# A change to a kernel

A Trainium2 kernel in raw Bass for eight cores. Each change is traced through the code before it is run; then its result is given, and at the end why.

## The inputs

The reference program's inputs, by name, type and shape, before any split over the cores:

~~~text
x: float32 [4, 256, 128]
ctx_1024: float32 [4, 512, 128]
L0_attn_wq: float32 [128, 8, 128]
L0_attn_wk: float32 [128, 8, 128]
L0_attn_wv: float32 [128, 8, 128]
L0_attn_wo: float32 [8, 128, 128]
L0_xattn_cos: float32 [512, 32]
L0_xattn_sin: float32 [512, 32]
L0_xattn_ln_lat_g: float32 [128]
L0_xattn_ln_lat_b: float32 [128]
L0_xattn_ln_ctx_g: float32 [128]
L0_xattn_ln_ctx_b: float32 [128]
L0_xattn_Wq: float32 [128, 1024]
L0_xattn_Wkv: float32 [128, 2048]
L0_xattn_Wo: float32 [1024, 128]
L0_xattn_bo: float32 [128]
L0_ffn_ln1_w: float32 [128]
L0_ffn_ln1_b: float32 [128]
L0_ffn_ln2_w: float32 [128]
L0_ffn_ln2_b: float32 [128]
L0_ffn_Wqkv: float32 [128, 384]
L0_ffn_bqkv: float32 [384]
L0_ffn_Wo: float32 [128, 128]
L0_ffn_bo: float32 [128]
L0_ffn_gate_W: float32 [128, 8]
L0_ffn_fc1_w: float32 [8, 512, 128]
L0_ffn_fc1_b: float32 [8, 512]
L0_ffn_fc2_w: float32 [8, 128, 512]
L0_ffn_fc2_b: float32 [8, 128]
~~~

## The kernel

This version passes the check below. Parts that the changes do not touch are left out, as marked.

~~~python
from collections import namedtuple
from contextlib import ExitStack
import numpy as np
import concourse.bass as bass
from concourse import mybir
F32 = mybir.dt.float32
F32R = mybir.dt.float32r
BF16 = mybir.dt.bfloat16
U32 = mybir.dt.uint32
ALU = mybir.AluOpType
ACT = mybir.ActivationFunctionType
AX = mybir.AxisListType
CORES = 8
P = 128
D = 128
B, S = 4, 256
NT = S // P
SC = 512
# ... lines 19 to 25 stand in the diff
FT = FF // P
EPS = 1e-5
MASKED = -1e30
CLIP_LO, CLIP_HI = float(np.exp(np.float32(-11.0))), float(np.exp(np.float32(11.0)))
C_ID, C_MASK, C_IOTA, C_LOW = 0, P, 3 * P, 3 * P + E
# ... lines 31 to 37 left out
def wait(eng, sem, n):
    if n > 0:
        eng.wait_ge(sem, n)
# ... lines 41 to 43 left out
def build(nc, ctx, a, out):
    def sb(name, shape, dt=F32):
        return ctx.enter_context(nc.sbuf_tensor(name, shape, dt))
    def sem(name):
        return ctx.enter_context(nc.semaphore(name))
    def sems(text):
        return [sem(n) for n in text.split()]
    PS = ctx.enter_context(nc.psum_tensor("PS", [P, 8, 512], F32))
    def bank(i):
        return PS[:, i, :]
    def mm3(pe, o, w_hi, w_lo, m_hi, m_lo, start=True, stop=True):
        pe.matmul(o, w_hi, m_hi, start=start, stop=False)
        pe.matmul(o, w_hi, m_lo, start=False, stop=False)
        return pe.matmul(o, w_lo, m_hi, start=False, stop=stop)
    def keep_clock(pe, n, o):
        for _ in range(n):
            pe.matmul(o, idle[:, 0:P], idle[:], start=True, stop=True)
    idle = sb("idle", [P, 512], BF16)
    const = sb("const", [P, N_CONST])
    ident = const[:, C_ID:C_ID + P]
# ... lines 64 to 83 left out
    cT_hi, cT_lo = sb("cT_hi", [P, SC], F32R), sb("cT_lo", [P, SC], F32R)
    lT = sb("lT", [P, S])
# ... lines 86 to 92 left out
    experts = arena_a[:, 0:E * N_EXP].rearrange("p (e n) -> p e n", e=E)
    aw_hi, aw_lo = sb("aw_hi", [P, AH * 256], F32R), sb("aw_lo", [P, AH * 256], F32R)
# ... lines 95 to 126 stand in the diff
    fmx, fden, frd = (sb(n, [P, 2, 4]) for n in ("fmx", "fden", "frd"))
# ... lines 128 to 141 left out
    in_const, in_xT, in_rope, in_ctx, in_vec, in_xtok, in_cs = sems(
# ... lines 143 to 149 left out
        return Norm(*(sem(f"{name}_{s}") for s in ("raw", "stats", "eps", "rstd", "out")),
                    sb(f"{name}_stat", [P, n, 6]), sb(f"{name}_mv", [P, n, 2]),
                    sb(f"{name}_r", [P, n]), n)
# ... lines 153 to 184 left out
    def ln2_rstd(pool, ln, i):
        pool.wait_ge(ln.eps, i + 1)
        pool.tensor_tensor(ln.r[:, i, :], ln.v[:, i, :], half[:, 0:NT], ALU.pow).then_inc(ln.rstd, 1)
    def ln2_apply(dve, ln, i, src, dst, tiles, done):
        dve.wait_ge(ln.rstd, i + 1)
        for t in range(tiles):
            dve.tensor_scalar(dst[:, t, :], src[:, t, :], ln.mv[:, t, 0:1], ln.r[:, i, t:t + 1],
                              ALU.subtract, ALU.mult).then_inc(done, 1)
    p_warm, p_mask, p_xT, p_idle, p_half, p_zero = sems("p_warm p_mask p_xT p_idle p_half p_zero")
    a_whi, a_wlo, a_whi2, a_wlo2, a_W, a_wvhi, a_wvlo, a_V, a_vsb = sems(
        "a_whi a_wlo a_whi2 a_wlo2 a_W a_wvhi a_wvlo a_V a_vsb")
    a_qk, a_rot, a_sum, a_S, a_max, a_exp, a_rden, a_prob, a_PT, a_pT, a_PV = sems(
# ... lines 197 to 204 stand in the diff
        "f_wq f_qb f_lb f_T f_act f_QK f_V f_hid f_std f_zero f_vsb m2_x2b")
    g_S, g_max, g_exp, g_rd, g_prob, g_PT, g_pTa, g_pTv, g_O, g_oT, g_Y = sems(
        "g_S g_max g_exp g_rd g_prob g_PT g_pTa g_pTv g_O g_oT g_Y")
# ... lines 208 to 237 stand in the diff
    AW_PARTS = [(0, 256), (256, 512), (512, 1024), (1024, 1536), (1536, 2048)]
# ... lines 239 to 242 left out
    with nc.Block() as block:
        @block.sync
        def _(sp):
            sp.dma_start(xT[:], a["xT"]).then_inc(in_xT, 16)
            def aw_part(c):
                sp.dma_start(aw[:, c * 512:(c + 1) * 512], a["a_w"][c]).then_inc(in_aw[c], 16)
            def xw_part(c):
                cs = slice(c * 512, c * 512 + 512)
                sp.dma_start(xw[:, cs], a["x_w"][:, cs]).then_inc(in_xw[c], 16)
            def wvo_part(g):
                sp.dma_start(awvo[:, g], a["a_wvo"][g]).then_inc(in_wvo[g], 16)
            aw_part(0)
            sp.dma_start(a_rope, a["a_rope"]).then_inc(in_rope, 16)
            aw_part(1)
            sp.dma_start(ctx_tok[:], a["ctx_tok"]).then_inc(in_ctx, 16)
            wvo_part(0)
# ... lines 259 to 268 stand in the diff
            sp.dma_start(x_tok[:], a["x_tok"]).then_inc(in_xtok, 16)
            sp.dma_start(rows[:], a["rows"]).then_inc(in_late, 16)
            sp.dma_start(x_wo[:], a["x_wo"]).then_inc(in_late, 16)
# ... lines 272 to 276 left out
            sp.wait_ge(a_PV, AH)
# ... lines 278 to 281 left out
            sp.wait_ge(out_done, 16)
# ... lines 283 to 301 stand in the diff
                for j in range(4):
# ... lines 303 to 306 left out
            keep_clock(pe, IDLE_START, bank(YB))
            for k in range(AH + 4):
                for u in ((0, 1) if k == 0 else (k + 1,)):
                    if u < AH:
# ... lines 311 to 313 left out
                        for j in range(2):
                            ws = slice(u * 256 + j * P, u * 256 + j * P + P)
# ... lines 316 to 347 left out
                if 0 <= u < AH:
# ... lines 349 to 355 left out
                    pe.matmul(s[:, S:3 * P], q[:, P:S], kk[:, P:S], start=False, stop=True,
                              skip_group_check=True).then_inc(a_S, 1)
                if k == 1:
                    pe.wait_ge(ln_c.out, CT)
                    for t in range(CT):
                        last = pe.transpose(PS[:, CB, t * P:(t + 1) * P], ctx_tok[:, t, :], ident)
                    last.then_inc(c_T, 1)
# ... lines 363 to 463 stand in the diff
                pe.wait_ge(ln_2.out, t + 1)
                last = pe.transpose(PS[:, TB, t * P:(t + 1) * P], norm[:, t, :], ident)
            last.then_inc(f_T, 1)
            keep_clock(pe, IDLE_T, bank(QK_BANK[0]))
# ... lines 468 to 473 left out
            def group_scores(g, p):
                pe.wait_ge(f_std, g + 1)
                wait(pe, g_exp, 4 * (g - 1) + 2 * p + 2)
                for hh in (2 * p, 2 * p + 1):
                    pe.matmul(PS[:, SB + hh, 0:S], ident16[:], mask16[:, 0:2, :], start=True, stop=False,
                              skip_group_check=True)
# ... lines 480 to 531 left out
            HB, EB, GB, TB, BB = 0, (2, 3, 7), 4, 5, 6
# ... lines 533 to 564 left out
        def _(act):
# ... lines 566 to 569 left out
            def split_aw(c):
                cs = slice(*AW_PARTS[c])
                act.wait_ge(in_aw[max(c - 1, 0)], 16)
                act.copy(aw_hi[:, cs], aw[:, cs]).then_inc(a_whi2, 1)
            act.wait_ge(in_const, 16)
            act.copy(ident16[:], ident).then_inc(p_mask, 1)
            for j in (0, 2):
                last = act.copy(mask16[:, j:j + 2, :].rearrange("p a b -> p (a b)"),
# ... lines 578 to 590 stand in the diff
                act.copy(wvo_hi[:], bank(WV)).then_inc(a_wvhi, 1)
            split_aw(2)
            act.wait_ge(c_neg, 1)
            for t in range(CT):
                act.activation(ctx_tok[:, t, :], ctx_tok[:, t, :], ACT.Identity, bias=c_mean[:, t:t + 1])\
                   .then_inc(c_sub, 1)
            for k in range(AH + 3):
# ... lines 598 to 618 left out
                if k == 0:
                    act.wait_ge(ln_c.rstd, 1)
                    act.wait_ge(p_zero, 1)
                    for t in range(CT):
                        act.wait_ge(c_sub, t + 1)
                        act.activation(ctx_tok[:, t, :], ctx_tok[:, t, :], ACT.Identity, bias=zero[:],
                                       scale=ln_c.r[:, t:t + 1]).then_inc(ln_c.out, 1)
                if k == 1:
                    act.wait_ge(c_T, 1)
                    act.wait_ge(in_vec, 16)
                    act.activation(cT[:], bank(CB), ACT.Identity, bias=vec[:, V_CTX + 1:V_CTX + 2],
                                   scale=vec[:, V_CTX:V_CTX + 1]).then_inc(c_act, 1)
                    act.wait_ge(c_act, 1)
                    act.copy(cT_hi[:], cT[:]).then_inc(c_hi, 1)
# ... lines 633 to 637 left out
                if c is not None:
# ... lines 639 to 680 stand in the diff
                           scale=vec[:, V_LN1:V_LN1 + 1]).then_inc(f_act, 1)
            def high(g):
                act.wait_ge(f_lb, 2)
                act.wait_ge(f_QK, g + 1)
                for j, cols in enumerate((slice(0, P), slice(P, 3 * P))):
                    act.activation(f_hi[:, g, cols], PS[:, QK_BANK[g], cols], ACT.Identity,
                                   bias=low_bias[:, j, g:g + 1], scale=const[:, C_LOW + j:C_LOW + j + 1])\
# ... lines 688 to 715 left out
            HB, TB = 0, 5
            act.wait_ge(d_T, 1)
            act.activation(nT[:], PS[:, TB, 0:P], ACT.Identity, bias=vec[:, V_LN2 + 1:V_LN2 + 2],
                           scale=vec[:, V_LN2:V_LN2 + 1]).then_inc(d_nT, 1)
# ... lines 720 to 729 left out
        def _(dve):
# ... lines 731 to 733 left out
            dve.tensor_tensor(xT_lo[:], xT[:], xT_hi[:].bitcast(F32), ALU.subtract).then_inc(p_xT, 1)
            def low_aw(c):
                cs = slice(*AW_PARTS[c])
                dve.tensor_tensor(aw_lo[:, cs], aw[:, cs], aw_hi[:, cs].bitcast(F32), ALU.subtract)\
                   .then_inc(a_wlo, 1)
            for c in range(2):
                cs = slice(*AW_PARTS[c])
                dve.wait_ge(in_aw[0], 16)
                dve.tensor_copy(aw_hi[:, cs], aw[:, cs]).then_inc(a_whi, 1)
# ... lines 743 to 763 stand in the diff
                    dve.wait_ge(a_S, u + 1)
                    s = bank(SB + u % 2)
                    dve.tensor_reduce(nmax[:, u % 2, 0:1], s[:, 0:S], AX.X, ALU.max, negate=True)
                    dve.tensor_reduce(nmax[:, u % 2, 1:2], s[:, S:3 * P], AX.X, ALU.max, negate=True)\
                       .then_inc(a_max, 1)
                u = k
                if u < AH:
                    dve.wait_ge(a_qk, u + 1)
                    dve.wait_ge(in_rope, 16)
                    wait(dve, a_S, u - 1)
                    raw = bank(QK + u % 2)
# ... lines 775 to 777 left out
                    for r in range(2):
                        to, fr = slice(64 * r, 64 * r + 64), slice(64 - 64 * r, 128 - 64 * r)
# ... lines 780 to 782 left out
                    last.then_inc(a_rot, 1)
                if k == 0:
# ... lines 785 to 788 left out
                    dve.tensor_scalar(c_mean[:], ln_c.mv[:, :, 0], -1.0, None, ALU.mult).then_inc(c_neg, 1)
                if k == 2:
# ... lines 791 to 797 stand in the diff
                    dve.reciprocal(rden[:, u % 2, :], den[:, u % 2, :]).then_inc(a_rden, 1)
                    dve.wait_ge(a_rden, u + 1)
                    wait(dve, a_PT, u - 1)
                    for i in range(2):
                        cols = slice(S * i, S + P * i)
                        dve.tensor_scalar(prob[:, u % 2, cols], PS[:, SB + u % 2, cols], rden[:, u % 2, i:i + 1],
                                          None, ALU.mult).then_inc(a_prob, 1)
                if k in (1, 4):
# ... lines 806 to 812 stand in the diff
            for t in range(NT):
                dve.tensor_tensor(total[:, t, :], total[:, t, :], x_tok[:, t, :], ALU.add).then_inc(ln_1.sum, 1)
# ... lines 815 to 841 stand in the diff
                   .then_inc(ln_2.sum, 1)
            ln2_stats(dve, ln_2, resid)
            ln2_apply(dve, ln_2, 0, resid, norm, NT, ln_2.out)
            ln2_apply(dve, ln_2, 1, resid, x2, 1, ln_2.first)
            SB, PT, VB, YB = 3, 0, 2, 7
# ... lines 847 to 854 left out
            def group_max(g, p):
                hs = slice(2 * p, 2 * p + 2)
# ... lines 857 to 859 left out
            def group_norm(g, p):
                hs = slice(2 * p, 2 * p + 2)
# ... lines 862 to 868 left out
            def values():
                dve.wait_ge(f_V, 1)
                dve.wait_ge(f_zero, 1)
                dve.tensor_tensor(fv[:, :, :, 0:FD],
                                  PS[:, VB, 0:S].rearrange("p (t h d) -> p t h d", t=NT, d=FD),
                                  rows[:, 2, :].rearrange("p (h d) -> p h d", d=FD).unsqueeze(1)
                                  .to_broadcast([P, NT, FH, FD]), ALU.add).then_inc(f_vsb, 1)
# ... lines 876 to 903 left out
            GB, BB, EB = 4, 6, (2, 3, 7)
# ... lines 905 to 929 left out
            for e in range(E):
                dve.wait_ge(e_Y, e + 1)
                dve.wait_ge(e_acc, e + 1)
                dve.scalar_tensor_tensor(acc[:, 0, :], PS[:, EB[e % 3], 0:D], gates[:, e:e + 1], acc[:, 0, :],
                                         ALU.mult, ALU.add).then_inc(e_acc, 1)
# ... lines 935 to 938 left out
        def _(pool):
            def low_aw(c):
                cs = slice(*AW_PARTS[c])
# ... lines 942 to 974 stand in the diff
            pool.memset(euler[:], float(np.e))
            pool.memset(ones[:], 1.0).then_inc(x_ones, 1)
            pool.wait_ge(p_half, 1)
            for k in range(AH + 3):
                if k == 1:
                    ln_rstd(pool, ln_c)
                if k < AH:
# ... lines 982 to 991 stand in the diff
                    c = POOL_XW[k]
                    cs = slice(XW_CHUNKS[c], XW_CHUNKS[c] + 512)
                    pool.wait_ge(x_whi, c + 1)
# ... lines 995 to 1020 stand in the diff
            pool.tensor_scalar(qk_bias[:, 0, :], vec[:, V_BQ:V_BQ + FG], FD ** -0.5, None, ALU.mult).then_inc(f_qb, 1)
            pool.tensor_copy(qk_bias[:, 1, :], vec[:, V_BK:V_BK + FG]).then_inc(f_qb, 1)
            pool.wait_ge(f_qb, 2)
            for j in range(2):
                pool.tensor_scalar(low_bias[:, j, :], qk_bias[:, j, :], const[:, C_LOW + j:C_LOW + j + 1], None,
                                   ALU.mult).then_inc(f_lb, 1)
# ... lines 1027 to 1033 stand in the diff
            pool.wait_ge(ln_2.first, 1)
            pool.tensor_tensor(resid[:, 0, :], x2[:, 0, :], rows[:, 1, :], ALU.add).then_inc(m2_x2b, 1)
# ... lines 1036 to 1038 left out
            pool.tensor_tensor(res3[:], x2[:, 0, :], x3[:, 0, :], ALU.add).then_inc(d_res, 1)
            ln_rstd(pool, ln_o)
def constants(h):
# ... lines 1042 to 1046 left out
    part = np.arange(P) % 32 // FD
# ... lines 1048 to 1057 left out
def kernel(**x):
    import concourse.bacc as bacc
    from concourse.bass_utils import run_bass_kernel_spmd
    x = {k: np.asarray(v) for k, v in x.items()}
    def tiles(v):
# ... lines 1063 to 1068 stand in the diff
    bqk = np.broadcast_to(bqk, (2 * FG, 4, 4, FD)).reshape(2 * FG, P).T
    f_wo = np.zeros((4, 32, FG, D), np.float32)
    f_wo[:, :FD] = x["L0_ffn_Wo"].reshape(FG, 4, FD, D).transpose(1, 2, 0, 3)
    fc1 = x["L0_ffn_fc1_w"].transpose(0, 2, 1)
# ... lines 1073 to 1080 stand in the diff
                                         x["L0_ffn_ln2_w"], x["L0_ffn_ln2_b"]], 1), bqk], 1),
        "rows": np.broadcast_to(np.stack([x["L0_xattn_bo"], x["L0_ffn_bo"],
                                          x["L0_ffn_bqkv"][2 * D:]])[None], (P, 3, D)),
# ... lines 1084 to 1091 stand in the diff
        "gate_w": x["L0_ffn_gate_W"],
        "fc2_b": x["L0_ffn_fc2_b"],
        "experts": np.concatenate([fc1, fc2, fb1], 2),
    }
    shared = {k: np.ascontiguousarray(v) for k, v in shared.items()}
    maps = []
    for core in range(CORES):
        b, h = divmod(core, 2)
        const, rope = constants(h)
        xs = x["x"][b].reshape(NT, P, D)[[h, 1 - h]]
# ... lines 1102 to 1117 left out
~~~

## The check

Each version is built for the chip and then run in the instruction-level simulator with its race detector on. The run must end, and the outputs must be finite and agree with the reference within bounds. A version can fail by a data race, a semaphore race, a deadlock, NaN or inf, wrong values, a read of memory that it has not written, or a refusal by the build. The simulator fills memory that was never written with NaN and refuses most reads of bytes that still belong to an earlier tile.

## Change 1, to the kernel above

~~~diff
--- before.py
+++ after.py
@@ -19,7 +19,8 @@
 CT = SC // P
 AH = 8
 XH, XD = 16, 64
-XP = XH // 2
+XQ = XH // 4
+XS = 2 * XQ
 FH, FD = 16, 8
 FG = FH // 4
 E, FF = 8, 512
@@ -95,32 +96,30 @@
     wvo_hi, wvo_lo = sb("wvo_hi", [P, 512], F32R), sb("wvo_lo", [P, 512], F32R)
     v_sb = sb("v_sb", [P, NT, AH * D])
     nmax, den, rden = (sb(n, [P, 2, 2]) for n in ("nmax", "den", "rden"))
-    krot = sb("krot", [P, 2, CT, 512])
-    k_t2 = sb("k_t2", [P, 2, 512])
-    k_term = sb("k_term", [P, 512])
-    x_cos = sb("x_cos", [P, CT, XD // 2])
-    x_sin = sb("x_sin", [P, CT, XD // 2])
-    x_sin2 = sb("x_sin2", [P, CT, 2, XD // 2])
+    kT = sb("kT", [P, XQ, 2, SC])
+    k_t2 = sb("k_t2", [P, 2, SC])
+    x_cos = sb("x_cos", [P, SC])
+    x_sin = sb("x_sin", [P, SC])
     arena_x = sb("arena_x", [P, 16 * 256])
     xw = arena_x[:, 0:2048]
-    xp = arena_x[:].rearrange("p (b i t n) -> p b i t n", b=2, i=2, t=CT)
+    xp = arena_x[:].rearrange("p (b i c n) -> p b i c n", b=2, i=4, c=2)
     xw_hi, xw_lo = sb("xw_hi", [P, 2048], F32R), sb("xw_lo", [P, 2048], F32R)
     xwq = sb("xwq", [P, XH * XD])
-    xv = sb("xv", [P, CT, XP, 2, XD])
-    kS = sb("kS", [P, 2, SC])
-    qS = sb("qS", [P, 2, S])
-    ones = sb("ones", [P, XD])
-    xs2 = sb("xs2", [P, 2, 2, S])
-    xs1 = sb("xs1", [P, 2, 2, S])
+    xv = sb("xv", [P, CT, XH, 2, 32])
+    qS = sb("qS", [P, 2, 2 * S])
+    ones = sb("ones", [P, 32])
+    xs = sb("xs", [P, 2, 4, S])
+    xs_b = sb("xs_b", [P, 4, S])
+    k_term = xs[:, 1].rearrange("p (a i) n -> p a (i n)", a=2)
     xrd = sb("xrd", [P, S])
     OT = v_sb[:].rearrange("p t (u n) -> p (t u) n", n=S)
-    x_wo = sb("x_wo", [P, XP, D])
+    x_wo = sb("x_wo", [P, 2 * XQ, D])
     f_wqk = sb("f_wqk", [P, 2 * FG * P])
     f_wv = sb("f_wv", [P, D])
     f_wo = sb("f_wo", [P, FG, D])
     fT = sb("fT", [P, S])
     f_hi, f_st = sb("f_hi", [P, FG, 3 * P], F32R), sb("f_st", [P, FG, 3 * P], F32R)
-    fv = xv[:].rearrange("p t u i d -> p (t u i d)")[:, 0:NT * FH * 32]\
+    fv = xv[:].rearrange("p t h a d -> p (t h a d)")[:, 0:NT * FH * 32]\
         .rearrange("p (t h d) -> p t h d", t=NT, h=FH)
     fs = arena_x[:, 0:2048].rearrange("p (b h n) -> p b h n", b=2, h=4)
     fpT = arena_x[:, 2048:4096].rearrange("p (b j n) -> p b j n", b=2, j=8)
@@ -197,8 +196,8 @@
         "a_qk a_rot a_sum a_S a_max a_exp a_rden a_prob a_PT a_pT a_PV")
     c_neg, c_sub, c_T, c_act, c_hi, c_lo = sems("c_neg c_sub c_T c_act c_hi c_lo")
     l_T, l_act, l_res, m_x1b = sems("l_T l_act l_res m_x1b")
-    x_sinp, x_whi, x_wlo, x_ones, x_kv, x_kvout, x_t1, x_t2, x_pt, x_ksum, x_T, x_kT = sems(
-        "x_sinp x_whi x_wlo x_ones x_kv x_kvout x_t1 x_t2 x_pt x_ksum x_T x_kT")
+    x_whi, x_wlo, x_ones, x_kv, x_kvout, x_kprod, x_pt, x_ksum = sems(
+        "x_whi x_wlo x_ones x_kv x_kvout x_kprod x_pt x_ksum")
     x_Q, x_qT, x_S, x_exp, x_clip, x_s2, x_s1, x_O, x_D, x_rd, x_on, x_Y = sems(
         "x_Q x_qT x_S x_exp x_clip x_s2 x_s1 x_O x_D x_rd x_on x_Y")
     f_wq, f_qb, f_lb, f_T, f_act, f_QK, f_V, f_hid, f_std, f_zero, f_vsb, m2_x2b = sems(
@@ -208,30 +207,26 @@
     d_x3, d_res, d_T, d_nT, d_G, d_gl, d_top, d_ti, d_tf, d_w, d_e, d_one, d_g, d_gT, d_gTs, d_B = sems(
         "d_x3 d_res d_T d_nT d_G d_gl d_top d_ti d_tf d_w d_e d_one d_g d_gT d_gTs d_B")
     e_H, e_gelu, e_Y, e_acc = sems("e_H e_gelu e_Y e_acc")
-    KV = [("key", 0, 0), ("key", 0, 1), ("key", 0, 2), ("key", 0, 3), ("key", 1, 0), ("key", 1, 1),
-          ("key", 1, 2), ("key", 1, 3)] + [("value", n // CT, n % CT) for n in range(2 * CT)]
-    KV_BANK = [2] * 7 + [7, 0] * 3 + [7, 7, 7]
+    KV = [("key", 0, 0), ("key", 0, 1), ("key", 1, 0), ("key", 1, 1), ("value", 0, 0), ("value", 0, 1),
+          ("value", 0, 2), ("key", 2, 0), ("value", 0, 3), ("key", 2, 1), ("value", 1, 0), ("value", 1, 1),
+          ("key", 3, 0), ("value", 1, 2), ("key", 3, 1), ("value", 1, 3)]
+    KV_BANK = [2] * 7 + [7, 0, 1, 2, 0, 7, 0, 2, 0]
     KV_MID = {8: 6, 9: 8}
     KV_END = {2: 0, 3: 1, 4: 2, 5: 3, 6: 4, 7: 5, 8: 7, 9: 9, 10: 10}
     KV_NORM, KV_LATE = range(11, 15), range(15, 16)
+    KV_DVE = [j for j, (kind, n, _) in enumerate(KV) if kind == "key" and n >= 2]
+    KV_ACT = [j for j in range(len(KV)) if j not in KV_DVE]
     XK, XV = 0, 1024
     XW_CHUNKS = [XK, XK + 512, XV, XV + 512]
-    ROPE_DVE = [(0, 3), (1, 0), (1, 1)]
-    ROPE_POOL = [(0, 0), (0, 1), (0, 2), (1, 2), (1, 3)]
-    ROTATED = [(0, 0), (0, 1), (0, 2), (0, 3), (1, 0), (1, 2), (1, 1), (1, 3)]
-    POOL_ROPE = {4: ((0, 0), (0, 1)), 5: ((0, 2),), 6: ((1, 0), (1, 1)), 7: ((1, 2), (2, 0)), 8: ((2, 1), (2, 2))}
+    POOL_ROPE = {4: ((0, 0), (0, 1)), 5: ((0, 2),), 6: ((0, 3), (0, 4)), 7: ((0, 5), (1, 0)), 8: ((1, 1),),
+                 9: ((1, 2), (1, 3)), 10: ((1, 4), (1, 5))}
     POOL_XW = {1: 0, 3: 1, 5: 2, 8: 3}
-    def q_bank(u):
-        return 0 if u == 1 else 2
-    def sum_bank(u):
-        return 2 if u == XP - 1 else 7
-    def out_bank(u):
-        return 3 if u == XP - 1 else 7
-    def rotated(g, st):
-        return ROTATED.index((g, st)) + 1
-    def kv_column(j):
-        kind, g, _ = KV[j]
-        return (XK if kind == "key" else XV) + 512 * g
+    def out_bank(n):
+        return (7, 2)[n % 2]
+    def kv_columns(j):
+        kind, n, part = KV[j]
+        return slice(XK + 256 * n + P * part, XK + 256 * n + P * part + P) if kind == "key" else \
+            slice(XV + 512 * n, XV + 512 * n + 512)
     IDLE_START, IDLE_LN1, IDLE_LN2, IDLE_T, IDLE_S, IDLE_LN3 = 10, 4, 10, 3, 6, 8
     COPY_ACT = (0, 1)
     QK_BANK = (0, 1, 2, 7)
@@ -259,10 +254,10 @@
             xw_part(0)
             aw_part(2)
             xw_part(1)
+            aw_part(3)
+            wvo_part(1)
             sp.dma_start(x_cos[:], a["x_cos"]).then_inc(in_cs, 16)
             sp.dma_start(x_sin[:], a["x_sin"]).then_inc(in_cs, 16)
-            aw_part(3)
-            wvo_part(1)
             xw_part(2)
             xw_part(3)
             sp.dma_start(xwq[:], a["x_w"][:, 2048:3072]).then_inc(in_late, 16)
@@ -283,19 +278,27 @@
         @block.tensor
         def _(pe):
             QK, CB, SB, PT, YB, WV = 0, 2, 3, 5, 6, 7
+            def drained(j):
+                if j in KV_DVE:
+                    pe.wait_ge(x_kprod, KV_DVE.index(j) + 1)
+                else:
+                    pe.wait_ge(x_kvout, KV_ACT.index(j) + 1)
             def kv_tile(j):
                 pe.wait_ge(c_lo, 1)
-                pe.wait_ge(x_wlo, XW_CHUNKS.index(kv_column(j)) + 1)
+                ws = kv_columns(j)
+                pe.wait_ge(x_wlo, XW_CHUNKS.index(ws.start // 512 * 512) + 1)
                 earlier = [i for i in range(j) if KV_BANK[i] == KV_BANK[j]]
                 if earlier:
-                    pe.wait_ge(x_kvout, earlier[-1] + 1)
+                    drained(earlier[-1])
                 elif KV_BANK[j] == WV:
                     pe.wait_ge(a_vsb, 4)
-                elif KV_BANK[j] == QK:
-                    pe.wait_ge(a_rot, AH - 1)
-                t = slice(KV[j][2] * P, KV[j][2] * P + P)
-                ws = slice(kv_column(j), kv_column(j) + 512)
-                mm3(pe, bank(KV_BANK[j]), cT_hi[:, t], cT_lo[:, t], xw_hi[:, ws], xw_lo[:, ws]).then_inc(x_kv, 1)
+                elif KV_BANK[j] in (QK, QK + 1):
+                    pe.wait_ge(a_rot, AH - 1 + KV_BANK[j] - QK)
+                if KV[j][0] == "key":
+                    mm3(pe, bank(KV_BANK[j]), xw_hi[:, ws], xw_lo[:, ws], cT_hi[:], cT_lo[:]).then_inc(x_kv, 1)
+                else:
+                    t = slice(KV[j][2] * P, KV[j][2] * P + P)
+                    mm3(pe, bank(KV_BANK[j]), cT_hi[:, t], cT_lo[:, t], xw_hi[:, ws], xw_lo[:, ws]).then_inc(x_kv, 1)
             def value_output_weights(g):
                 pe.wait_ge(in_wvo[g], 16)
                 wait(pe, a_vsb, 2 * g)
@@ -363,101 +366,99 @@
                     value_output_weights(0)
                 if k in KV_END:
                     kv_tile(KV_END[k])
-            YB, TB, QB, SB, OB = 0, 1, 2, 3, 7
-            def keys_T(u):
-                pe.wait_ge(x_ksum, CT * (u // 4 + 1))
-                wait(pe, x_kT, u)
-                for st in range(CT):
-                    last = pe.transpose(PS[:, TB, st * P:(st + 1) * P],
-                                        krot[:, u // 4, st, (u % 4) * P:(u % 4 + 1) * P], ident)
-                last.then_inc(x_T, 1)
+            YB, QB, SB = 0, 1, 3
             for j in KV_NORM:
                 kv_tile(j)
-            keys_T(0)
-            keep_clock(pe, IDLE_LN1, bank(SB))
-            pe.wait_ge(x_kvout, 7)
+            drained(9)
             for t in range(NT):
                 pe.wait_ge(ln_1.out, t + 1)
                 last = pe.transpose(PS[:, QB, t * P:(t + 1) * P], norm[:, t, :], ident)
             last.then_inc(l_T, 1)
-            def queries(u):
+            def queries(n):
                 pe.wait_ge(l_act, 1)
                 pe.wait_ge(in_late, LATE)
-                if u == 1:
-                    pe.wait_ge(x_kvout, 1 + max(j for j in KV_NORM if KV_BANK[j] == q_bank(u)))
+                wait(pe, x_qT, 2 * n)
+                wait(pe, x_rd, n - 1)
+                for part in range(2):
+                    w = (2 * n + part) * P
+                    pe.matmul(PS[:, QB, part * S:(part + 1) * S], xwq[:, w:w + P], lT[:],
+                              start=True, stop=True, skip_group_check=True).then_inc(x_Q, 1)
+            def scores(s):
+                n, j = s // 2, s % 2
+                pe.wait_ge(x_ksum, 2 * n + 2)
+                if s == 0:
+                    pe.wait_ge(l_res, 1)
+                wait(pe, x_exp, 2 * s)
+                for c in range(2):
+                    ks = slice((2 * j + c) * P, (2 * j + c + 1) * P)
+                    for part in range(2):
+                        pe.wait_ge(x_qT, 2 * n + 1 + part)
+                        for i in range(4):
+                            r = slice(32 * i, 32 * i + 32)
+                            last = pe.matmul(PS[:, SB + i, c * S:(c + 1) * S], kT[r, n, part, ks],
+                                             qS[r, n % 2, part * S:(part + 1) * S], start=(part == 0),
+                                             stop=(part == 1), skip_group_check=True)
+                last.then_inc(x_S, 1)
+            def denominators(n):
+                pe.wait_ge(x_ones, 1)
+                pe.wait_ge(x_qT, 2 * min(n + 1, XQ - 1) + 2)
+                wait(pe, x_rd, n)
+                if n < XQ - 1:
+                    pe.wait_ge(x_s1, 2 * n + 2)
                 else:
-                    wait(pe, x_qT, u)
-                pe.matmul(PS[:, q_bank(u), 0:S], xwq[:, u * P:(u + 1) * P], lT[:],
-                          start=True, stop=True).then_inc(x_Q, 1)
-            def scores(u, j):
-                pe.wait_ge(x_kT, u + 1)
-                pe.wait_ge(x_qT, u + 1)
-                wait(pe, x_exp, 2 * u + j - 1)
-                if u == 0 and j == 1:
-                    pe.wait_ge(l_res, 1)
+                    pe.wait_ge(x_s2, 4 * n + 2)
+                for i in range(4):
+                    last = pe.matmul(PS[32 * i:32 * i + 32, QB, 0:S], ones[:], xs[:, n % 2, i, :],
+                                     start=True, stop=(n < XQ - 1), skip_group_check=True)
+                if n == XQ - 1:
+                    pe.wait_ge(x_clip, 2 * XS)
+                    for c in range(2):
+                        for i in range(4):
+                            last = pe.matmul(PS[32 * i:32 * i + 32, QB, 0:S], ones[:], xp[:, 1, i, c, :],
+                                             start=False, stop=(c == 1), skip_group_check=True)
+                last.then_inc(x_D, 1)
+            def values(s):
+                n, j = s // 2, s % 2
+                pe.wait_ge(x_clip, 2 * s + 2)
+                pe.wait_ge(x_kvout, len(KV_ACT))
+                pe.wait_ge(x_kprod, len(KV_DVE))
+                wait(pe, x_on, 2 * n - 2)
                 for c in range(2):
-                    st = 2 * j + c
-                    for i in range(2):
-                        r = slice(64 * i, 64 * i + 64)
-                        last = pe.matmul(PS[:, SB + 2 * j + i, c * S:(c + 1) * S], kS[r, u % 2, st * P:(st + 1) * P],
-                                         qS[r, u % 2, :], start=True, stop=True, skip_group_check=True)
-                last.then_inc(x_S, 1)
-            def denominators(u):
-                if u == XP - 1:
-                    pe.wait_ge(x_clip, 2 * u + 2)
-                else:
-                    pe.wait_ge(x_s1, u + 1)
-                pe.wait_ge(x_ones, 1)
-                parts = CT if u == XP - 1 else 1
-                for st in range(parts):
-                    for i in range(2):
-                        p = xp[:, u % 2, i, st, :] if u == XP - 1 else xs1[:, u % 2, i, :]
-                        last = pe.matmul(PS[64 * i:64 * i + 64, sum_bank(u), S:2 * S], ones[:], p,
-                                         start=(st == 0), stop=(st == parts - 1), skip_group_check=True)
-                last.then_inc(x_D, 1)
-            def pair_sums(u):
-                if sum_bank(u) != OB:
-                    denominators(u)
-                pe.wait_ge(x_clip, 2 * u + 2)
-                pe.wait_ge(x_kvout, len(KV))
-                if out_bank(u) == OB:
-                    wait(pe, x_on, u)
-                else:
-                    pe.wait_ge(x_exp, 2 * XP)
-                for st in range(CT):
-                    for i in range(2):
-                        last = pe.matmul(PS[64 * i:64 * i + 64, out_bank(u), 0:S], xv[:, st, u, i, :],
-                                         xp[:, u % 2, i, st, :], start=(st == 0), stop=(st == CT - 1),
-                                         skip_group_check=True)
+                    for part in range(2):
+                        for i in range(4):
+                            last = pe.matmul(PS[32 * i:32 * i + 32, out_bank(n), part * S:(part + 1) * S],
+                                             xv[:, 2 * j + c, 4 * n + i, part, :], xp[:, s % 2, i, c, :],
+                                             start=(j == 0 and c == 0 and part == 0), stop=(j == 1 and c == 1),
+                                             skip_group_check=True)
                 last.then_inc(x_O, 1)
-                if sum_bank(u) == OB:
-                    denominators(u)
-            queries(0)
-            queries(1)
-            scores(0, 0)
-            scores(0, 1)
-            for k in range(XP + 2):
-                if k + 1 < XP:
-                    keys_T(k + 1)
-                if k + 2 < XP:
-                    queries(k + 2)
-                if 0 < k < XP:
-                    scores(k, 0)
-                    scores(k, 1)
-                if k == 0:
-                    for j in KV_LATE:
-                        kv_tile(j)
-                u = k - 1
-                if 0 <= u < XP:
-                    pair_sums(u)
-                u = k - 2
-                if u >= 0:
-                    pe.wait_ge(x_kvout, len(KV))
+            def outputs(n):
+                pe.wait_ge(x_kvout, len(KV_ACT))
+                for part in range(2):
+                    u = 2 * n + part
                     pe.wait_ge(x_on, u + 1)
                     for t in range(NT):
                         last = pe.matmul(PS[:, YB, t * D:(t + 1) * D], OT[:, u, t * P:(t + 1) * P], x_wo[:, u, :],
-                                         start=(u == 0 and t == 0), stop=(u == XP - 1), skip_group_check=True)
-                    last.then_inc(x_Y, 1)
+                                         start=(u == 0 and t == 0), stop=(u == 2 * XQ - 1), skip_group_check=True)
+                last.then_inc(x_Y, 1)
+            queries(0)
+            for s in range(XS + 1):
+                if s < XS:
+                    scores(s)
+                if s == 0:
+                    for j in KV_LATE:
+                        kv_tile(j)
+                    queries(1)
+                if s % 2 == 1 and 1 < s // 2 + 1 < XQ:
+                    queries(s // 2 + 1)
+                if s == XS:
+                    denominators(XQ - 1)
+                if s > 0:
+                    values(s - 1)
+                if s % 2 == 0 and 0 < s < XS:
+                    denominators(s // 2 - 1)
+                if s % 2 == 1 and s >= 3:
+                    outputs((s - 3) // 2)
+            outputs(XQ - 1)
             TB, VB, SB, PT, OB, YB = 7, 2, 3, 0, 2, 7
             keep_clock(pe, IDLE_LN2, bank(TB))
             for t in range(NT):
@@ -578,13 +579,15 @@
                                 const[:, C_MASK:C_MASK + 2 * P])
             last.then_inc(p_mask, 1)
             def kv_out(j):
-                kind, g, st = KV[j]
+                kind, n, st = KV[j]
+                if j in KV_DVE:
+                    return
                 act.wait_ge(x_kv, j + 1)
                 if kind == "key":
-                    act.copy(krot[:, g, st, :], bank(KV_BANK[j])).then_inc(x_kvout, 1)
+                    act.copy(kT[:, n, st, :], bank(KV_BANK[j])).then_inc(x_kvout, 1)
                 else:
-                    act.copy(xv[:, st, 4 * g:4 * g + 4, :, :],
-                             bank(KV_BANK[j]).rearrange("p (u i d) -> p u i d", u=4, i=2)).then_inc(x_kvout, 1)
+                    act.copy(xv[:, st, 8 * n:8 * n + 8, :, :],
+                             bank(KV_BANK[j]).rearrange("p (h a d) -> p h a d", h=8, a=2)).then_inc(x_kvout, 1)
             CB, SB, PT, WV = 2, 3, 5, 7
             def high_wvo(g):
                 act.wait_ge(a_W, g + 1)
@@ -639,42 +642,34 @@
                     cs = slice(XW_CHUNKS[c], XW_CHUNKS[c] + 512)
                     act.wait_ge(in_xw[XW_CHUNKS[c] // 512], 16)
                     act.copy(xw_hi[:, cs], xw[:, cs]).then_inc(x_whi, 1)
-            TB, QB, SB = 1, 2, 3
+            QB, SB = 1, 3
             for j in KV_NORM:
                 kv_out(j)
-            def keys_copy(u):
-                act.wait_ge(x_T, u + 1)
-                wait(act, x_S, 2 * u - 2)
-                act.copy(kS[:, u % 2, :], PS[:, TB, :]).then_inc(x_kT, 1)
-            def queries_copy(u):
-                act.wait_ge(x_Q, u + 1)
-                wait(act, x_S, 2 * u - 2)
-                act.copy(qS[:, u % 2, :], PS[:, q_bank(u), 0:S]).then_inc(x_qT, 1)
-            keys_copy(0)
+            def queries_copy(n, parts):
+                act.wait_ge(x_Q, 2 * n + parts.stop)
+                wait(act, x_S, 2 * n - 2)
+                cs = slice(parts.start * S, parts.stop * S)
+                act.copy(qS[:, n % 2, cs], PS[:, QB, cs]).then_inc(x_qT, parts.stop - parts.start)
             act.wait_ge(l_T, 1)
             act.activation(lT[:], PS[:, QB, 0:S], ACT.Identity, bias=vec[:, V_LAT + 1:V_LAT + 2],
                            scale=vec[:, V_LAT:V_LAT + 1]).then_inc(l_act, 1)
-            queries_copy(0)
-            queries_copy(1)
-            for k in range(XP):
-                def exps(j):
-                    act.wait_ge(x_S, 2 * k + j + 1)
-                    wait(act, x_O, k - 1)
-                    wait(act, x_s2, 2 * (k - 2) + j + 1)
-                    act.activation(xp[:, k % 2, :, 2 * j:2 * j + 2, :].rearrange("p i t n -> p i (t n)"),
-                                   PS[:, SB + 2 * j:SB + 2 * j + 2, :], ACT.Exp, scale=XD ** -0.5).then_inc(x_exp, 1)
-                if k == 0:
-                    exps(0)
-                if k + 1 < XP:
-                    keys_copy(k + 1)
-                if k > 0:
-                    exps(0)
-                exps(1)
-                if k == 0:
+            queries_copy(0, slice(0, 1))
+            queries_copy(0, slice(1, 2))
+            for s in range(XS):
+                for m in range(2):
+                    act.wait_ge(x_S, s + 1)
+                    wait(act, x_O, s - 1)
+                    if s >= 2:
+                        act.wait_ge(x_s2, 2 * (s - 2) + m + 1)
+                    act.activation(xp[:, s % 2, 2 * m:2 * m + 2, :, :].rearrange("p i c n -> p (i c n)"),
+                                   PS[:, SB + 2 * m:SB + 2 * m + 2, :].rearrange("p a n -> p (a n)"),
+                                   ACT.Exp, scale=XD ** -0.5).then_inc(x_exp, 1)
+                if s == 0:
                     for j in KV_LATE:
                         kv_out(j)
-                if k + 2 < XP:
-                    queries_copy(k + 2)
+                    queries_copy(1, slice(0, 2))
+                if s % 2 == 1 and 1 < s // 2 + 1 < XQ:
+                    queries_copy(s // 2 + 1, slice(0, 2))
             TB, SB, PT, OB = 7, 3, 0, 2
             act.wait_ge(f_T, 1)
             act.activation(fT[:], PS[:, TB, 0:S], ACT.Identity, bias=vec[:, V_LN1 + 1:V_LN1 + 2],
@@ -743,21 +738,14 @@
                 dve.wait_ge(a_whi, c + 1)
                 low_aw(c)
             QK, SB, YB, WV = 0, 3, 6, 7
-            half_swap = "p (g a i) -> p g a i"
-            def key_rope(m):
-                g, st = ROPE_DVE[m]
-                raw = krot[:, g, st, :].rearrange(half_swap, g=8, a=2)
-                dve.wait_ge(x_kvout, KV.index(("key", g, st)) + 1)
-                dve.wait_ge(x_sinp, 2)
-                if m >= 2:
-                    dve.wait_ge(x_ksum, rotated(*ROPE_DVE[m - 2]))
-                dve.tensor_tensor(k_t2[:, m % 2, :].rearrange(half_swap, g=8, a=2), raw[:, :, ::-1, :],
-                                  x_sin2[:, st, :, :].unsqueeze(1).to_broadcast([P, 8, 2, XD // 2]),
-                                  ALU.mult).then_inc(x_t1, 1)
-                dve.wait_ge(x_t1, m + 1)
-                dve.tensor_tensor(raw, raw,
-                                  x_cos[:, st, :].unsqueeze(1).unsqueeze(1).to_broadcast([P, 8, 2, XD // 2]),
-                                  ALU.mult).then_inc(x_t2, 1)
+            def key_products(n, part):
+                j = KV.index(("key", n, part))
+                dve.wait_ge(x_kv, j + 1)
+                dve.wait_ge(in_cs, 32)
+                raw = bank(KV_BANK[j])
+                dve.tensor_tensor(kT[:, n, part, :], raw, x_cos[:], ALU.mult)
+                wait(dve, x_ksum, 2 * n - 1 + part if n > 2 else 0)
+                dve.tensor_tensor(k_t2[:, part, :], raw, x_sin[:], ALU.mult).then_inc(x_kprod, 1)
             for k in range(AH + 3):
                 u = k - 2
                 if 0 <= u < AH:
@@ -791,7 +779,7 @@
                     dve.wait_ge(c_hi, 1)
                     dve.tensor_tensor(cT_lo[:], cT[:], cT_hi[:].bitcast(F32), ALU.subtract).then_inc(c_lo, 1)
                 if k == AH + 1:
-                    key_rope(0)
+                    key_products(2, 0)
                 u = k - 2
                 if 0 <= u < AH:
                     dve.wait_ge(a_exp, 2 * u + 2)
@@ -806,7 +794,7 @@
                     dve.wait_ge(a_wvhi, k // 4 + 1)
                     dve.tensor_tensor(wvo_lo[:], bank(WV), wvo_hi[:].bitcast(F32), ALU.subtract).then_inc(a_wvlo, 1)
                 if k == AH + 2:
-                    key_rope(1)
+                    key_products(2, 1)
             dve.wait_ge(a_PV, AH)
             dve.wait_ge(in_xtok, 16)
             total = PS[:, YB, 0:NT * D].rearrange("p (t d) -> p t d", t=NT)
@@ -815,27 +803,33 @@
             ln2_stats(dve, ln_1, total)
             ln2_apply(dve, ln_1, 0, total, norm, NT, ln_1.out)
             dve.tensor_copy(resid[:], total).then_inc(l_res, 1)
-            YB, TB, QB, OB = 0, 1, 2, 7
-            key_rope(2)
-            for k in range(XP + 1):
-                def clip(j):
-                    dve.wait_ge(x_exp, 2 * k + j + 1)
-                    p = xp[:, k % 2, :, 2 * j:2 * j + 2, :].rearrange("p i t n -> p i (t n)")
-                    dve.tensor_scalar(p, p, CLIP_LO, CLIP_HI, ALU.max, ALU.min).then_inc(x_clip, 1)
-                if k < XP:
-                    clip(0)
-                    clip(1)
-                if k == XP - 1:
+            YB, QB = 0, 1
+            for part in range(2):
+                key_products(3, part)
+            def clip(s, m):
+                dve.wait_ge(x_exp, 2 * s + m + 1)
+                p = xp[:, s % 2, 2 * m:2 * m + 2, :, :].rearrange("p i c n -> p (i c n)")
+                dve.tensor_scalar(p, p, CLIP_LO, CLIP_HI, ALU.max, ALU.min).then_inc(x_clip, 1)
+            def normalise(n, pieces):
+                dve.wait_ge(x_D, n + 1)
+                dve.reciprocal(xrd[:], PS[:, QB, 0:S]).then_inc(x_rd, 1)
+                dve.wait_ge(x_rd, n + 1)
+                dve.wait_ge(x_O, 2 * n + 2)
+                w = 2 // pieces
+                for part in range(0, 2, w):
+                    dve.tensor_tensor(OT[:, 2 * n + part:2 * n + part + w, :],
+                                      PS[:, out_bank(n), part * S:(part + w) * S]
+                                      .rearrange("p (w n) -> p w n", w=w),
+                                      xrd[:].unsqueeze(1).to_broadcast([P, w, S]), ALU.mult).then_inc(x_on, w)
+            for s in range(XS):
+                if s % 2 == 1 and s >= 3:
+                    normalise((s - 3) // 2, 1)
+                for m in range(2):
+                    clip(s, m)
+                if s == XS - 2:
                     ln2_apply(dve, ln_1, 1, resid, x1, NT, ln_1.first)
-                u = k - 1
-                if 0 <= u < XP:
-                    dve.wait_ge(x_D, u + 1)
-                    wait(dve, x_on, u)
-                    dve.reciprocal(xrd[:], PS[:, sum_bank(u), S:2 * S]).then_inc(x_rd, 1)
-                    dve.wait_ge(x_rd, u + 1)
-                    dve.wait_ge(x_O, u + 1)
-                    dve.tensor_tensor(OT[:, u, :], PS[:, out_bank(u), 0:S], xrd[:], ALU.mult).then_inc(x_on, 1)
-            dve.wait_ge(x_Y, XP)
+            normalise(XQ - 1, 2)
+            dve.wait_ge(x_Y, XQ)
             dve.wait_ge(m_x1b, 1)
             for t in range(NT):
                 dve.tensor_tensor(resid[:, t, :], PS[:, YB, t * D:(t + 1) * D], x1[:, t, :], ALU.add)\
@@ -942,33 +936,26 @@
                 pool.wait_ge(a_whi2, c - 1)
                 pool.tensor_tensor(aw_lo[:, cs], aw[:, cs], aw_hi[:, cs].bitcast(F32), ALU.subtract)\
                     .then_inc(a_wlo2, 1)
-            def key_sum(m):
-                g, st = ROPE_DVE[m]
-                pool.wait_ge(x_t2, m + 1)
-                pool.tensor_tensor(krot[:, g, st, :], krot[:, g, st, :], k_t2[:, m % 2, :], ALU.add)\
-                    .then_inc(x_ksum, 1)
-            def key_rope_part(n, part):
-                g, st = ROPE_POOL[n]
-                half_swap = "p (g a i) -> p g a i"
-                raw = krot[:, g, st, :].rearrange(half_swap, g=8, a=2)
-                if part == 0:
-                    pool.wait_ge(x_kvout, KV.index(("key", g, st)) + 1)
-                    pool.wait_ge(x_sinp, 2)
-                    if n:
-                        pool.wait_ge(x_ksum, rotated(*ROPE_POOL[n - 1]))
-                    pool.tensor_tensor(k_term[:].rearrange(half_swap, g=8, a=2), raw[:, :, ::-1, :],
-                                       x_sin2[:, st, :, :].unsqueeze(1).to_broadcast([P, 8, 2, XD // 2]),
-                                       ALU.mult).then_inc(x_pt, 1)
-                elif part == 1:
-                    pool.wait_ge(x_pt, 2 * n + 1)
-                    pool.tensor_tensor(raw, raw, x_cos[:, st, :].unsqueeze(1).unsqueeze(1)
-                                       .to_broadcast([P, 8, 2, XD // 2]), ALU.mult).then_inc(x_pt, 1)
+            def key_rope(n, part):
+                raw_a, raw_b = kT[:, n, 0, :], kT[:, n, 1, :]
+                if part in (0, 1):
+                    pool.wait_ge(x_kvout, KV_ACT.index(KV.index(("key", n, part))) + 1)
+                    pool.wait_ge(in_cs, 32)
+                    wait(pool, x_ksum, 2 * n - part)
+                    pool.tensor_tensor(k_term[:, part, :], kT[:, n, part, :], x_sin[:], ALU.mult).then_inc(x_pt, 1)
+                elif part in (2, 3):
+                    pool.wait_ge(x_pt, 4 * n + part - 1)
+                    pool.tensor_tensor(kT[:, n, part - 2, :], kT[:, n, part - 2, :], x_cos[:], ALU.mult)\
+                        .then_inc(x_pt, 1)
                 else:
-                    pool.wait_ge(x_pt, 2 * n + 2)
-                    pool.tensor_tensor(krot[:, g, st, :], krot[:, g, st, :], k_term[:], ALU.add).then_inc(x_ksum, 1)
-            def key_rope(n):
-                for part in range(3):
-                    key_rope_part(n, part)
+                    pool.wait_ge(x_pt, 4 * n + 4)
+                    key_sums(n, part - 4, k_term)
+            def key_sums(n, which, term):
+                if which == 0:
+                    pool.tensor_tensor(kT[:, n, 1, :], kT[:, n, 1, :], term[:, 0, :], ALU.add).then_inc(x_ksum, 1)
+                else:
+                    pool.tensor_tensor(kT[:, n, 0, :], kT[:, n, 0, :], term[:, 1, :], ALU.subtract)\
+                        .then_inc(x_ksum, 1)
             pool.memset(idle[:], 0.0).then_inc(p_idle, 1)
             pool.memset(half[:], -0.5).then_inc(p_half, 1)
             pool.memset(zero[:], 0.0).then_inc(p_zero, 1)
@@ -982,10 +969,6 @@
                     pool.wait_ge(a_rot, k + 1)
                     pool.tensor_tensor(rot[:, k % 2, 0, :], rot[:, k % 2, 0, :], rot[:, k % 2, 1, :], ALU.add)\
                         .then_inc(a_sum, 1)
-                if k == 2:
-                    pool.wait_ge(in_cs, 32)
-                    pool.tensor_scalar(x_sin2[:, :, 0, :], x_sin[:], -1.0, None, ALU.mult).then_inc(x_sinp, 1)
-                    pool.tensor_copy(x_sin2[:, :, 1, :], x_sin[:]).then_inc(x_sinp, 1)
                 if k > 0 and aw_step(k) is not None:
                     low_aw(aw_step(k))
                 if k in POOL_XW:
@@ -995,26 +978,28 @@
                     pool.tensor_tensor(xw_lo[:, cs], xw[:, cs], xw_hi[:, cs].bitcast(F32), ALU.subtract)\
                         .then_inc(x_wlo, 1)
                 for n, part in POOL_ROPE.get(k, ()):
-                    key_rope_part(n, part)
-            key_sum(0)
+                    key_rope(n, part)
             ln2_rstd(pool, ln_1, 0)
-            key_sum(1)
-            key_rope(3)
-            key_sum(2)
-            key_rope_part(4, 0)
-            for k in range(XP - 1):
-                if k == 3:
+            for n in range(2, XQ):
+                pool.wait_ge(x_kprod, 2 * (n - 2) + 2)
+                for which in range(2):
+                    key_sums(n, which, k_t2)
+            for s in range(XS - 1):
+                n, j = s // 2, s % 2
+                if s == 3:
                     ln2_rstd(pool, ln_1, 1)
-                wait(pool, x_s1, k)
-                for j in range(2):
-                    pool.wait_ge(x_clip, 2 * k + j + 1)
-                    p = xp[:, k % 2, :, 2 * j:2 * j + 2, :]
-                    pool.tensor_tensor(xs2[:, j], p[:, :, 0, :], p[:, :, 1, :], ALU.add).then_inc(x_s2, 1)
-                pool.wait_ge(x_s2, 2 * k + 2)
-                wait(pool, x_D, k - 1)
-                pool.tensor_tensor(xs1[:, k % 2], xs2[:, 0], xs2[:, 1], ALU.add).then_inc(x_s1, 1)
-                if k < 2:
-                    key_rope_part(4, k + 1)
+                for m in range(2):
+                    hs = slice(2 * m, 2 * m + 2)
+                    pool.wait_ge(x_clip, 2 * s + m + 1)
+                    wait(pool, x_D, n - 1)
+                    to = xs[:, n % 2, hs, :] if j == 0 else xs_b[:, hs, :]
+                    pool.tensor_tensor(to, xp[:, s % 2, hs, 0, :], xp[:, s % 2, hs, 1, :], ALU.add).then_inc(x_s2, 1)
+                if j == 1:
+                    for m in range(2):
+                        hs = slice(2 * m, 2 * m + 2)
+                        pool.wait_ge(x_s2, 2 * s + m + 1)
+                        pool.tensor_tensor(xs[:, n % 2, hs, :], xs[:, n % 2, hs, :], xs_b[:, hs, :], ALU.add)\
+                            .then_inc(x_s1, 1)
             pool.wait_ge(in_vec, 16)
             pool.wait_ge(in_late, LATE)
             pool.tensor_scalar(f_wqk[:, 0:FG * P], f_wqk[:, 0:FG * P], FD ** -0.5, None, ALU.mult).then_inc(f_wq, 1)
@@ -1027,7 +1012,7 @@
             pool.wait_ge(ln_1.first, NT)
             pool.wait_ge(in_late, LATE)
             pool.tensor_tensor(x1[:], x1[:], rows[:, 0:1, :].to_broadcast([P, NT, D]), ALU.add).then_inc(m_x1b, 1)
-            pool.wait_ge(x_O, XP)
+            pool.wait_ge(x_O, XS)
             pool.memset(fv[:], 0.0).then_inc(f_zero, 1)
             for i in range(2):
                 ln2_rstd(pool, ln_2, i)
@@ -1063,6 +1048,9 @@
         return v.reshape(-1, P, v.shape[-1]).transpose(1, 0, 2)
     wqk = np.concatenate([x["L0_attn_wq"], x["L0_attn_wk"]], 2).reshape(D, 4, 512).transpose(1, 0, 2)
     wkv = x["L0_xattn_Wkv"]
+    def halves(w):
+        return w.reshape(D, XQ, 4, 2, XD // 2).transpose(0, 1, 3, 2, 4).reshape(D, XH * XD)
+    x_wo = x["L0_xattn_Wo"].reshape(XQ, 4, 2, 32, D).transpose(1, 3, 0, 2, 4).reshape(P, 2 * XQ, D)
     qk = x["L0_ffn_Wqkv"][:, :2 * D].reshape(D, 2 * FG, 4, 1, FD)
     qk = np.broadcast_to(qk, (D, 2 * FG, 4, 4, FD)).reshape(D, 2 * FG * P)
     bqk = x["L0_ffn_bqkv"][:2 * D].reshape(2 * FG, 4, 1, FD)
@@ -1073,8 +1061,8 @@
     fc2 = x["L0_ffn_fc2_w"].reshape(E, D, FT, P).transpose(0, 3, 2, 1).reshape(E, P, FT * D)
     fb1 = x["L0_ffn_fc1_b"].reshape(E, FT, P).transpose(0, 2, 1)
     shared = {
-        "x_cos": x["L0_xattn_cos"].reshape(CT, P, XD // 2).transpose(1, 0, 2),
-        "x_sin": x["L0_xattn_sin"].reshape(CT, P, XD // 2).transpose(1, 0, 2),
+        "x_cos": np.tile(x["L0_xattn_cos"].T, (4, 1)),
+        "x_sin": np.tile(x["L0_xattn_sin"].T, (4, 1)),
         "vec": np.concatenate([np.stack([x["L0_xattn_ln_ctx_g"], x["L0_xattn_ln_ctx_b"],
                                          x["L0_xattn_ln_lat_g"], x["L0_xattn_ln_lat_b"],
                                          x["L0_ffn_ln1_w"], x["L0_ffn_ln1_b"],
@@ -1084,8 +1072,8 @@
         "a_w": wqk,
         "a_wvo": np.stack([x["L0_attn_wv"].transpose(2, 1, 0).reshape(D, 2, 4, D),
                            x["L0_attn_wo"].transpose(1, 0, 2).reshape(D, 2, 4, D)], 2).transpose(1, 0, 2, 3, 4),
-        "x_w": np.concatenate([wkv, x["L0_xattn_Wq"]], 1),
-        "x_wo": tiles(x["L0_xattn_Wo"]),
+        "x_w": np.concatenate([halves(wkv[:, :XH * XD]), wkv[:, XH * XD:], halves(x["L0_xattn_Wq"])], 1),
+        "x_wo": x_wo,
         "f_wqk": qk,
         "f_wv": x["L0_ffn_Wqkv"][:, 2 * D:],
         "f_wo": f_wo.reshape(P, FG, D),
~~~

### Trace

1. Hunks in diff order.
 - Constants: `XP` (8 head pairs) becomes `XQ` = 4 and `XS` = 8.
 - Buffers: `krot`, `kS`, `xs1`, `xs2`, `x_sin2` go. `kT`, `xs`, `xs_b` come. `k_t2`, `qS`, `ones`, `xv`, `xp`, `x_cos`, `x_sin` change shape. `k_term` aliases `xs[:, 1]`.
 - Semaphores: `x_t1`, `x_t2`, `x_sinp`, `x_T`, `x_kT` go and `x_kprod` comes.
 - Tables: `KV`, `KV_BANK`, `POOL_ROPE`, `KV_DVE`, `KV_ACT`.
 - DMA order: the cos/sin loads move later.
 - PE: `drained`, `kv_tile`, queries, scores, denominators, values and outputs are new.
 - ACT: `kv_out`, `queries_copy`, exps. DVE: `key_products`, `clip`, `normalise`. Pool: `key_rope`, `key_sums`, partial sums.
 - Host: `halves`, `x_wo`, tiled cos/sin.

2. Space and views. Old sizes apart from the unchanged ones: 16384 + 2048 + 2048 + 4096 + 2048 + 256 + 8192 = 35072 bytes. New: 16384 + 4096 + 4096 + 128 + 8192 + 4096 = 36992. Growth is 1920 bytes and the total cannot be formed. `xv` keeps 4096 elements and `fv` takes 1024. `k_term` is [P, 2, 512].

3. Host layout. `halves` gives columns 256n + 128a + 32i + d, which is what `kv_columns` and `w = (2 * n + part) * P` use. Values stay in head order, and `xv[:, st, 8n:8n+8]` splits 512 columns as 8·2·32. `x_wo` lands at partition 32i + d, row 2n + part, matching `OT`. `kT[n,1] += x0·sin` and `kT[n,0] -= x1·sin` reproduce the old `x_sin2` signs. Values agree.

4. KV banks. `KV_DVE` = [7, 9, 12, 14], and `KV_ACT` has 12 entries. The banks for j = 7..15 are 7, 0, 1, 2, 0, 7, 0, 2, 0. Tile 7 waits `a_vsb` 4, tile 8 `a_rot` 7, tile 9 `a_rot` 8. Tile 10 waits `x_kvout` 7, tile 11 waits 8, tile 12 `x_kprod` 1. Tiles 13, 14 and 15 wait `x_kvout` 10, 9 and 11. Each is the drain of the bank's previous tile. The weight waits are 1 for keys 0-1, 2 for keys 2-3, then 3 and 4 for values. The ACT calls for k up to 10 are left out; only their order could matter.

5. Key rotation on Pool. Could (1,1) overwrite `k_term[:, 1]` early? It waits only `x_ksum` 1, but (1,0) before it on the same queue waited for 2, the count of `key_sums(0,1)`. That closes it. `x_pt` goes 1..4 for n = 0 and 5..8 for n = 1, and the waits 4n+part-1 and 4n+4 match.

6. Key products on DVE. n = 3 waits `x_ksum` 5 and 6 before rewriting `k_t2[:, 0]` and `[:, 1]`. Those are the counts of `key_sums(2, 0)` and `(2, 1)`. Each product has one PSUM input and one SBUF input, which is legal. Product (2,0) needs `x_kv` 8 from PE k=8, and (2,1) needs 10 from k=9. PE k=9 needs nothing that follows (2,1).

7. `k_term` against `xs[:, 1]`. The first write of `xs[:, 1]` is at s=2, after `x_clip` 5. That clip follows `scores(2)`, which waited `x_ksum` 4, so the last reads of `k_term` are done.

8. PE scores. Row tile i writes only bank 3+i, so different row tiles never share a bank. In each c, part 0 starts and part 1 adds; the group is complete before the next c clears bits. The wait `x_exp` 2s frees the banks, and `l_res` frees bank 6 at s=0.

9. PE values. Quadrant i gets `start` only at j=0, c=0, part=0. Part 1 has no start and meets cleared bits, so it overwrites, as the Trainium skill's PSUM page describes for disjoint columns. For n=2, bank 7 waits `x_on` 2; for n=3, bank 2 waits 4. `x_kvout` 12 and `x_kprod` 4 cover the KV tiles.

10. Sums. `x_s2` reaches 14 over s = 0..6, exactly the last `4 * n + 2`. `x_s1` reaches 6. `xs` waits `x_D` n-1. `xs_b` is rewritten at s=2n+3, after a clip that depends on PE passing `denominators(n)` at s=2n+2, which waited `x_s1`. Closed.

11. `normalise` dropped the old `x_on` wait before the reciprocal. Is `xrd` overwritten under its reader? `x_D` 2 comes from `denominators(1)` at s=4, after `outputs(0)` at s=3 waited `x_on` 2. The same holds for `outputs(1)` and `outputs(2)`. Ordered.

12. Cycles: `normalise(0)` at DVE s=3 needs `denominators(0)` at PE s=2, which needs clips of s≤1, Pool's s=1 sum and `queries_copy(1)`. `queries(2)` needs `x_rd` 1 from it. At s=5, `queries(3)` needs `x_rd` 2, whose `x_D` 2 was issued at s=4. No cycle. The increments by 2 (`x_qT`, `x_on`) meet their waits numerically; the Trainium skill says compute semaphores step by 1, and the printed code does not show whether the builder objects.

13. Bank 1, query side. `queries(0)` issues two matmuls into one bank: `PS[:, QB, part * S:(part + 1) * S]`, each with `.then_inc(x_Q, 1)`. ACT runs `queries_copy(0, slice(0, 1))`, which waits `x_Q` for 0 + 1 = 1 and reads `PS[:, 1, 0:256]`. Does anything hold the second matmul until that copy is done? Before part 1 PE has no wait: `x_qT`, `x_rd`, `l_act` and `in_late` stand ahead of the loop, with 0 or already met. So PE writes columns 256:512 of bank 1 on all four quadrants while ACT may read columns 0:256 of the same bank and quadrants.

14. The bytes are disjoint, so an address-only view would let this through. The Trainium skill's PSUM page says that two engines on one bank × quadrant collide even at disjoint columns, and that accesses must be guarded by bank. The first copy's wait is satisfied exactly as part 1 begins, so overlap is the natural schedule. The later copies use `slice(0, 2)` and wait `x_Q` 4, 6, 8, after both matmuls; only n=0 is split.

15. Other uses of bank 1: tile 9 is drained by `x_kprod` 2 before the norm transposes. `l_act` precedes `queries(0)`. `denominators(n)` waits for the next query copies and for `x_rd` n. These hold.

16. Weighing. Layout, counts and buffer reuse trace cleanly. The one unordered pair is PE's second query matmul against ACT's first copy in bank 1, a PSUM bank conflict, met before any score is computed. Doubt remains over whether the check works by bank and over the increments by 2. The forecast is a data race of the PSUM bank kind.

Verdict before the run: it fails with a data race (chance of passing: 30 in 100).

### Result

The version failed with a data race.

~~~text
PsumBankConflict: PSUM bank conflict (core 0): Activation READ(PS) and the earlier PE WRITE(PS) both use PSUM bank 1, partitions 0-31, and nothing orders them: the earlier instruction is PE instruction #203 and engine Activation is only synchronized with PE instructions through #202.
Prior Instruction I-428 :  PE Matmult out=[dt.float32@PS_set+768:[[4096, 128], [1, 256]]] in=[dt.float32@lT_set:[[256, 128], [1, 256]], dt.float32@xwq_set+128:[[1024, 128], [1, 128]]] start_tensor_calc=True stop_tensor_calc=True tile_size=(128, 128) tile_position=(0, 0)  update:S[x_Q]++1
Current Instruction I-1315 : ACT TensorCopy wait:S[x_Q]>=1 out=[dt.float32@qS_set:[[1024, 128], [1, 256]]] in=[dt.float32@PS_set+512:[[4096, 128], [1, 256]]]  update:S[x_qT]++1
~~~

## Trying a fix

Steps 13 and 14 of the trace found this fault. ACT I-1315 reads `PS+512`, bank 1, on `x_Q` >= 1; PE I-428 writes `PS+768` in that bank and is the second query matmul, #203, one past #202. Both first-group copies must wait for `x_Q` 2, while the split copies may stay.

~~~diff
--- before.py
+++ after.py
@@ -647,5 +647,5 @@
                 kv_out(j)
             def queries_copy(n, parts):
-                act.wait_ge(x_Q, 2 * n + parts.stop)
+                act.wait_ge(x_Q, 2 * n + 2)
                 wait(act, x_S, 2 * n - 2)
                 cs = slice(parts.start * S, parts.stop * S)
~~~

Both matmuls of a group now complete before ACT reads bank 1, and `queries(1)` waits `x_qT` 2 before PE writes it again. Later groups already waited for 4, 6 and 8. PE issues both first matmuls without needing `x_qT`, so no cycle arises, and no count or space changes. The risk is a second fault that the early stop hid, in the sums, the values or a left-out line; the printed waits there trace cleanly, so a pass is likely. Chance of passing: 85 in 100.

The patched version passed the check.

The run confirms that no second fault stood behind the first, within the check; the patched version was not run on a chip. The patch cures the fault and gives up the overlap of the first copy with the second matmul. "Both first-group copies must wait" is too strong: holding part 1 of `queries(0)` until `x_qT` 1 would also order the pair, and the second copy already waited for `x_Q` 2.

## Why change 1 failed

The bytes are disjoint; the deciding rule, in the message and on the Trainium skill's PSUM page, goes by bank and quadrant. Before the change `q_bank` put the first two queries in banks 2 and 0, so a copy that waited for its own matmul was enough, and each later query waited until the earlier ones had been copied.

A chip would be harmed when the two overlap: the PSUM page records error 1004 and mostly wrong data for the colliding reader. Not run.

The trace in hindsight. Step 13 decided it, and step 14 supplied the bank × quadrant rule. Step 1 calls `kv_tile`, queries, scores and denominators new, but the old code already had functions of those names, which the change rewrites. It also lists `k_t2` among buffers that "change shape", but `SC = 512`, so `[P, 2, 512]` and `[P, 2, SC]` are the same shape; step 2's sums treat it correctly. The result settles step 16's doubt whether the check works by bank. The patched version keeps the increments by 2 on `x_qT` and `x_on` and passes, so step 12's doubt about the builder is settled too. Step 4 left the order of ACT's calls up to k = 10 to omitted lines; the pass shows no fault there. No second fault was named, and the run met none.

To carry over. When two matmuls that used separate PSUM banks are packed into one bank and write a common 32-partition quadrant of it, check that the first reader on another engine waits for the last matmul into that bank and quadrant, or that the next matmul waits for the reader, even where the columns are disjoint.
